# A change to a kernel

A Trainium2 kernel in raw Bass. Each change is traced through the code before it is run; then its result is given, and at the end why.

## The inputs

From the reference program:

~~~python
kernel_name = 'mk_seq_preln_d1_jaxref_r8_f4f777'
_drawn_inputs = setup_inputs
def setup_inputs(seed: int=0):
    np.random.seed(seed)
    _w = jnp.asarray
    def _L0_attn_setup():
        import jax, jax.numpy as jnp
        import numpy as np
        import math
        D = 128
        H = 16
        HEAD_D = D // H
        T = 256
        B = 4
        key = jax.random.key(seed)
        k1, k2, k3 = jax.random.split(key, 3)
        x = jax.random.normal(k1, (B, T, D), dtype=jnp.float32)
        w_attn = jax.random.normal(k2, (D, D + 2 * HEAD_D), dtype=jnp.float32) * (1.0 / math.sqrt(D))
        w_proj = jax.random.normal(k3, (D, D), dtype=jnp.float32) * (1.0 / math.sqrt(D))
        return {'x': x, 'w_attn': w_attn, 'w_proj': w_proj}
    _L0_attn_in = _L0_attn_setup()
    def _L0_ffn_setup():
        import jax, jax.numpy as jnp
        import numpy as np
        DIM = 128
        HEADS = 8
        NUM_EXPERTS = 8192
        NUM_KEYS = 32
        DIM_KEY = 64
        TOPK = 16
        def _rmsnorm(v, g):
            scale = jnp.sqrt(jnp.asarray(v.shape[-1], v.dtype))
            n = jnp.maximum(jnp.linalg.norm(v, axis=-1, keepdims=True), 1e-12)
            return v / n * g * scale
        key = jax.random.key(seed)
        ks = jax.random.split(key, 6)
        B, N = (2, 64)
        x = jax.random.normal(ks[0], (B, N, DIM), dtype=jnp.float32)
        gamma = jnp.ones((DIM,), dtype=jnp.float32)
        wq = jax.random.normal(ks[1], (2 * HEADS * DIM_KEY, DIM), dtype=jnp.float32) * 0.02
        keys = jax.random.normal(ks[2], (HEADS, NUM_KEYS, 2, DIM_KEY), dtype=jnp.float32) * 0.02
        table_down = jax.random.normal(ks[3], (NUM_EXPERTS, DIM), dtype=jnp.float32) * 0.02
        table_up = jax.random.normal(ks[4], (NUM_EXPERTS, DIM), dtype=jnp.float32) * 0.02
        return {'x': x, 'gamma': gamma, 'wq': wq, 'keys': keys, 'table_down': table_down, 'table_up': table_up}
    _L0_ffn_in = _L0_ffn_setup()
    _d = {'L0_attn_x': _L0_attn_in['x'], 'L0_attn_w_attn': _L0_attn_in['w_attn'], 'L0_attn_w_proj': _L0_attn_in['w_proj'], 'L0_ffn_gamma': _L0_ffn_in['gamma'], 'L0_ffn_wq': _L0_ffn_in['wq'], 'L0_ffn_keys': _L0_ffn_in['keys'], 'L0_ffn_table_down': _L0_ffn_in['table_down'], 'L0_ffn_table_up': _L0_ffn_in['table_up']}
    _x0 = _d['L0_attn_x']
    _d['L0_attn_x'] = jax.random.normal(jax.random.fold_in(jax.random.key(seed), 1), (16, 256, 128), dtype=_x0.dtype)
    del _x0
    return _d
def setup_inputs(seed=0):
    import zlib
    import numpy as np
    out = dict(_drawn_inputs(seed))
    spreads = {'L0_ffn_gamma': (1.0, 0.6)}
    factors = {'L0_ffn_wq': 8.0, 'L0_ffn_keys': 8.0, 'L0_ffn_table_down': 8.0, 'L0_ffn_table_up': 8.0}
    for name, (base, spread) in spreads.items():
        noise = np.random.default_rng([zlib.crc32(name.encode()), seed]).standard_normal(out[name].shape)
        drawn = base * np.exp(spread * noise) if base else spread * noise
        out[name] = jnp.asarray(drawn.astype(out[name].dtype))
    for name, factor in factors.items():
        out[name] = (out[name] * factor).astype(out[name].dtype)
    return out
~~~

## The kernel

This version passes the check below. Parts that the changes do not touch are left out, as marked.

~~~python
import concourse.bass as bass
from concourse import mybir
from contextlib import ExitStack
FP32 = mybir.dt.float32
BF16 = mybir.dt.bfloat16
FP16 = mybir.dt.float16
ALU = mybir.AluOpType
ACT = mybir.ActivationFunctionType
AX = mybir.AxisListType
P = 128
BATCHES, T, D = 16, 256, 128
TILES = T // P
H, HD = 16, 8
FH, KEYS, DK = 8, 32, 64
EXPERTS = KEYS * KEYS
CH = EXPERTS // P
TOPK = 16
LISTS = 2 * FH
LN_EPS = 1e-5
MASKED = -float(2 ** 100)
LOWEST = -3.0e38
SIM_PEAK = float(2 ** 15)
Q_PIECE = (0, 0, 0, 1, 1, 2)
K_PIECE = (0, 1, 2, 0, 1, 0)
STACK = len(Q_PIECE) * HD
PAIR_BLOCKS = ((0, 1, 16), (1, 1, 8), (2, 2, 5), (4, 4, 3), (8, 8, 1))
PAIRS = sum(na * nb for _, na, nb in PAIR_BLOCKS)
BANK = 512
MAX_STEPS = 12
def later(batch):
    return not isinstance(batch, int) or batch > 0
def held(eng, value):
    return value if isinstance(value, int) else eng.to_reg(value)
def build(nc, x, w_attn, w_proj, gamma, wq, keys, down, up, consts, out):
    ctx = ExitStack()
    with ctx:
        def sb(name, shape, dt=FP32):
            return ctx.enter_context(nc.sbuf_tensor(name, shape, dt))
        raised = {}
        def signal(name, per_batch=1):
            sem = ctx.enter_context(nc.semaphore(name))
            raised[sem] = per_batch
            return sem
        def at(sem, batch, n):
            return batch * raised[sem] + n
        def every(sem, batch):
            return at(sem, batch, raised[sem])
        y_scratch = nc.dram_tensor("y_scratch", (2 * HD, H, T), FP32, kind="Internal").ap()
        q_scratch = nc.dram_tensor("q_scratch", (P, 3, T), BF16, kind="Internal").ap()
        SEL = P + 4 * BANK + T
# ... lines 51 to 80 left out
        late_scores = sb("late_scores", [P, H, T], BF16)
        halves = [sb("halves", [P, H, TILES, P], BF16)]
# ... lines 83 to 131 left out
        score = [ctx.enter_context(nc.psum_tensor(f"score{n}", [P, EXPERTS], FP32)) for n in range(2)]
        att = [ctx.enter_context(nc.psum_tensor(f"att{n}", [P, BANK], FP32)) for n in range(2)]
        misc = [ctx.enter_context(nc.psum_tensor(f"misc{n}", [P, BANK], FP32)) for n in range(2)]
# ... lines 135 to 151 left out
        qk_rest_made = signal("qk_rest_made")
        qk_middle = signal("qk_middle")
        qk_low = signal("qk_low")
        v_next_made = signal("v_next_made")
# ... lines 156 to 158 left out
        max_kept = signal("max_kept", MAX_STEPS)
        max_step = signal("max_step", 6)
        max_tp = signal("max_tp")
        max_t_made = signal("max_t_made")
# ... lines 163 to 187 left out
        piece_t_made = signal("piece_t_made", 2)
        hidden = signal("hidden", 2)
        act_made = signal("act_made", 2)
        SELECT = 3 * LISTS + len(PAIR_BLOCKS) + 1 + 3 * FH + 1
# ... lines 192 to 200 left out
        prob_made = signal("prob_made", TILES * FH)
# ... lines 202 to 205 left out
        gated = signal("gated", 2)
# ... lines 207 to 210 left out
        def schedule(eng, prologue, iteration):
            prologue()
            iteration(0, d=False, f=True, a=True, p=True)
            with eng.Fori(1, BATCHES - 2) as i:
                iteration(i, d=True, f=True, a=True, p=True)
            iteration(BATCHES - 2, d=True, f=True, a=True, p=False)
            iteration(BATCHES - 1, d=True, f=True, a=False, p=False)
            iteration(BATCHES, d=True, f=False, a=False, p=False)
# ... lines 219 to 300 left out
            def iteration(i, d, f, a, p):
                if p:
                    load_x(i + 2)
                if a:
                    load_residual(i + 1)
                    place_max_row(i + 1)
                    spread_weighed(i + 1)
                if d:
                    store(i - 1)
                if p:
                    stack_pieces(i + 2)
# ... lines 312 to 314 left out
        def _(eng):
# ... lines 316 to 320 left out
            def qk_low_piece(b):
                eng.wait_ge(qk_middle, every(qk_middle, b))
                if later(b):
                    eng.wait_ge(stack_in, at(stack_in, b, 0))
                    eng.wait_ge(scratch_in, at(scratch_in, b, 0))
                eng.tensor_tensor(qk_piece[:, 2, :], qk_rest[:, :], qk_piece[:, 1, :],
                                  ALU.subtract).then_inc(qk_low, 1)
            def scale(b):
                eng.wait_ge(ln2_step, every(ln2_step, b))
                if later(b):
                    eng.wait_ge(xn_made, at(xn_made, b, 0))
                eng.tensor_tensor(scale2[:, :], bounded[:, :], half_neg[:, :], ALU.pow).then_inc(scale2_made, 1)
            def sim_low_piece(b, j):
                eng.wait_ge(sim_high, at(sim_high, b, j + 1))
                if later(b):
                    eng.wait_ge(piece_tp, at(piece_tp, b, 0))
                v = sim[:, j, :].rearrange("p (h k) -> p h k", h=FH)
                eng.tensor_tensor(pieces[:, j, :, 1, :], v, pieces[:, j, :, 0, :],
                                  ALU.subtract).then_inc(sim_low, 1)
            def add_head(b, j, h):
                eng.wait_ge(prob_masked, at(prob_masked, b, j * FH + h + 1))
                if h == 1:
                    if later(b):
                        eng.wait_ge(acc_tp, at(acc_tp, b, 0))
                    so_far = prob[:, j * FH, :]
                else:
                    eng.wait_ge(acc_added, at(acc_added, b, j * (FH - 1) + h - 1))
                    so_far = acc[:, j, :]
                eng.tensor_tensor(acc[:, j, :], so_far, prob[:, j * FH + h, :], ALU.add).then_inc(acc_added, 1)
# ... lines 350 to 364 left out
            def iteration(i, d, f, a, p):
                if p:
                    rstd(i + 2)
                if f:
                    add_head(i, 0, 1)
                    add_head(i, 0, 2)
                if p:
                    qk_low_piece(i + 2)
                if f:
                    add_head(i, 0, 3)
                if a:
                    scale(i + 1)
                if f:
                    add_head(i, 0, 4)
                    add_head(i, 0, 5)
                    add_head(i, 0, 6)
                if a:
                    sim_low_piece(i + 1, 0)
                    sim_low_piece(i + 1, 1)
                if f:
                    add_head(i, 0, 7)
                    for h in range(1, FH):
                        add_head(i, 1, h)
            schedule(eng, prologue, iteration)
        @block.scalar
        def _(eng):
            def xhat_back(b):
                eng.wait_ge(xhat_tp, every(xhat_tp, b))
                if later(b):
                    eng.wait_ge(v_made, at(v_made, b, 0))
                eng.activation(xhat_t[:, :], misc[0][:, 0:T], ACT.Copy).then_inc(xhat_t_made, 1)
            def qk_high_piece(b):
                eng.wait_ge(qk_made, every(qk_made, b))
                if later(b):
                    eng.wait_ge(stack_in, at(stack_in, b, 0))
                    eng.wait_ge(scratch_in, at(scratch_in, b, 0))
                eng.activation(qk_piece[:, 0, :], misc[1][:, :], ACT.Copy).then_inc(qk_high, 1)
            def qk_middle_piece(b):
                eng.wait_ge(qk_rest_made, every(qk_rest_made, b))
                eng.activation(qk_piece[:, 1, :], qk_rest[:, :], ACT.Copy).then_inc(qk_middle, 1)
            def v_back(b):
                eng.wait_ge(v_made, every(v_made, b))
                if later(b):
                    eng.wait_ge(v_copied, at(v_copied, b, 0))
                eng.activation(v_next[:, :, :], misc[0][:, 0:TILES * HD].rearrange("p (j e) -> p j e", e=HD),
                               ACT.Copy).then_inc(v_next_made, 1)
            def copy_v(b):
                if later(b):
                    eng.wait_ge(av_made, at(av_made, b, 0))
                else:
                    eng.wait_ge(setup_pool, 4)
                eng.wait_ge(v_next_made, every(v_next_made, b))
                eng.activation(v_cols[:, :, 0:HD], v_next[:, :, :], ACT.Copy).then_inc(v_copied, 1)
            def max_scores_back(b, u):
                eng.wait_ge(max_scores, at(max_scores, b, u + 1))
                if u == 0 and later(b):
                    eng.wait_ge(max_step, at(max_step, b, 0))
                if u < 4:
                    dst = halves[0][:, 4 * u:4 * u + 4, 0, :]
                    src = att[u % 2][:, :].rearrange("p (h k) -> p h k", h=4)
                else:
                    dst = late_scores[:, 2 * (u - 4):2 * (u - 3), :].rearrange("p h k -> p (h k)")
                    src = att[u % 2][:, :]
                eng.activation(dst, src, ACT.Copy).then_inc(max_kept, 1)
            def max_back(b):
                eng.wait_ge(max_tp, every(max_tp, b))
                if later(b):
                    eng.wait_ge(max_row_in, at(max_row_in, b, 0))
                eng.activation(max_t[:, :], misc[0][0:H * TILES, 0:P], ACT.Copy).then_inc(max_t_made, 1)
            def att_exp(b, u):
                if u == 0 and later(b):
                    eng.wait_ge(av_made, at(av_made, b, 0))
                eng.wait_ge(att_scores, at(att_scores, b, u + 1))
                if u < 8:
                    dst = probs0[:, 2 * u:2 * u + 2, :].rearrange("p h t -> p (h t)")
                else:
                    dst = probs1[:, 4 * (u - 8):4 * (u - 7), :].rearrange("p h t -> p (h t)")
                eng.activation(dst, att[u % 2][:, :], ACT.Exp, scale=float(HD) ** -0.5).then_inc(att_probs, 1)
            def weighed_back(b):
                eng.wait_ge(av_made, every(av_made, b))
                if later(b):
                    eng.wait_ge(av_stored, at(av_stored, b, 0))
                for n in range(2):
                    eng.activation(weighed[:, n, :], att[n][:, :], ACT.Copy).then_inc(av_kept, 1)
            def copy_x2(b):
                eng.wait_ge(x2_made, every(x2_made, b))
                if later(b):
                    eng.wait_ge(fin_made, at(fin_made, b, 0))
                eng.activation(x2_kept[:, :, :], x2[:, :, :], ACT.Copy).then_inc(x2_copied, 1)
            def xn_back(b):
                eng.wait_ge(xn_tp, every(xn_tp, b))
                if later(b):
                    eng.wait_ge(hidden, at(hidden, b, 0))
                    eng.wait_ge(sim_made, at(sim_made, b, 0))
                eng.activation(xn_t[:, :], misc[0][:, 0:T], ACT.Copy).then_inc(xn_t_made, 1)
            def sim_back(b, j):
                eng.wait_ge(sim_made, at(sim_made, b, j + 1))
                if later(b):
                    eng.wait_ge(select_step, at(select_step, b, 0))
                    eng.wait_ge(sim_low, at(sim_low, b, 0))
                eng.activation(sim[:, j, :], misc[1 - j][:, :], ACT.Copy).then_inc(sim_kept, 1)
                eng.wait_ge(sim_kept, at(sim_kept, b, j + 1))
                if later(b):
                    eng.wait_ge(piece_tp, at(piece_tp, b, 0))
                v = sim[:, j, :].rearrange("p (h k) -> p h k", h=FH)
                eng.activation(pieces[:, j, :, 0, :], v, ACT.Copy).then_inc(sim_high, 1)
            def pieces_back(b, j):
                eng.wait_ge(piece_tp, at(piece_tp, b, j + 1))
                if later(b):
                    eng.wait_ge(scores_made, at(scores_made, b, 0))
                eng.activation(pieces_t[:, j, :, :].rearrange("p h t -> p (h t)"),
                               misc[j][:, :].bitcast(FP16), ACT.Copy).then_inc(piece_t_made, 1)
            def activate(b, n):
                eng.wait_ge(hidden, at(hidden, b, n + 1))
                if later(b):
                    eng.wait_ge(gated, at(gated, b, 0))
                eng.activation(act_t[:, 4 * n:4 * n + 4, :].rearrange("p c t -> p (c t)"),
                               score[n][:, :], ACT.Gelu).then_inc(act_made, 1)
            def best_exp(b, j):
                eng.wait_ge(shifted_made, at(shifted_made, b, j + 1))
                if not later(b):
                    eng.wait_ge(unit_step, 6)
                eng.activation(exps[:, j, :, :].rearrange("p h k -> p (h k)"),
                               shifted[:, j, :, :].rearrange("p h k -> p (h k)"), ACT.Exp,
                               scale=unit[:, :]).then_inc(exps_made, 1)
            def log_sum(b, j):
                eng.wait_ge(total_made, at(total_made, b, j + 1))
                eng.activation(log_total[:, j, :], total[:, j, :], ACT.Ln).then_inc(log_made, 1)
            def threshold(b, j):
                eng.wait_ge(cut_arg_made, at(cut_arg_made, b, j + 1))
                eng.activation(cut_prob[:, j, :], cut_arg[:, j, :], ACT.Exp).then_inc(cut_prob_made, 1)
            def pair_probs(b, j, h):
                g = j * FH + h
                eng.wait_ge(scores_made, at(scores_made, b, g + 1))
                if later(b):
                    eng.wait_ge(acc_added, at(acc_added, b - 1, j * (FH - 1) + max(h, 1)))
                elif g == 0:
                    eng.wait_ge(setup_dve, 3)
                    eng.wait_ge(norms_made, 1)
                eng.activation(prob[:, g, :], score[g % 2][:, :], ACT.Exp, bias=neg_lse[:, j, h:h + 1],
                               scale=unit[:, :]).then_inc(prob_made, 1)
            def prologue():
                xhat_back(0)
# ... lines 508 to 524 left out
            def iteration(i, d, f, a, p):
                if a:
                    copy_v(i + 1)
                    for u in range(MAX_STEPS):
                        max_scores_back(i + 1, u)
                if f:
                    pieces_back(i, 0)
                    pieces_back(i, 1)
                    best_exp(i, 0)
                if a:
                    max_back(i + 1)
                if f:
                    log_sum(i, 0)
                    threshold(i, 0)
                if a:
                    for u in range(MAX_STEPS):
                        att_exp(i + 1, u)
                if p:
                    xhat_back(i + 2)
                if f:
                    activate(i, 0)
                    activate(i, 1)
                if a:
                    weighed_back(i + 1)
                if p:
                    qk_high_piece(i + 2)
                    v_back(i + 2)
                if f:
                    copy_x2(i)
                    pair_probs(i, 0, 0)
                    pair_probs(i, 0, 1)
                    best_exp(i, 1)
                    pair_probs(i, 0, 2)
                if p:
                    qk_middle_piece(i + 2)
                if f:
                    pair_probs(i, 0, 3)
                    log_sum(i, 1)
                    pair_probs(i, 0, 4)
                    pair_probs(i, 0, 5)
                    threshold(i, 1)
                    pair_probs(i, 0, 6)
                    pair_probs(i, 0, 7)
                    pair_probs(i, 1, 0)
                    pair_probs(i, 1, 1)
                if a:
                    xn_back(i + 1)
                if f:
                    pair_probs(i, 1, 2)
                    pair_probs(i, 1, 3)
                if a:
                    sim_back(i + 1, 0)
                    sim_back(i + 1, 1)
                if f:
                    for h in range(4, FH):
                        pair_probs(i, 1, h)
            schedule(eng, prologue, iteration)
        @block.vector
        def _(eng):
# ... lines 584 to 597 left out
            def make_xhat(b):
                eng.wait_ge(rstd1_made, every(rstd1_made, b))
                eng.wait_ge(ln1_step, every(ln1_step, b))
                if later(b):
                    eng.wait_ge(xhat_tp, at(xhat_tp, b, 0))
                for j in range(TILES):
                    eng.tensor_scalar(xhat[:, j, :], xin[:, j, :], mv1[:, j, 0:1], rstd1[:, j:j + 1],
                                      ALU.subtract, ALU.mult).then_inc(xhat_made, 1)
            def qk_remainder(b):
                eng.wait_ge(qk_high, every(qk_high, b))
                eng.wait_ge(qk_made, every(qk_made, b))
                if later(b):
                    eng.wait_ge(qk_low, at(qk_low, b, 0))
                eng.tensor_tensor(qk_rest[:, :], misc[1][:, :], qk_piece[:, 0, :],
                                  ALU.subtract).then_inc(qk_rest_made, 1)
            def fold_max(b):
                if later(b):
                    eng.wait_ge(max_tp, at(max_tp, b, 0))
                eng.wait_ge(max_kept, every(max_kept, b))
                eng.tensor_tensor(halves[0][:, :, 1, :], late_scores[:, :, 0:P], late_scores[:, :, P:T],
                                  ALU.max).then_inc(max_step, 1)
                for n in range(1, 5):
                    eng.wait_ge(max_step, at(max_step, b, n))
                    wide = halves[n - 1][:, :, :, :].rearrange("p h j k -> p (h j) k")
                    half = wide.shape[2] // 2
                    eng.tensor_tensor(halves[n][:, :, :, :].rearrange("p h j k -> p (h j) k"), wide[:, :, 0:half],
                                      wide[:, :, half:2 * half], ALU.max).then_inc(max_step, 1)
                eng.wait_ge(max_step, at(max_step, b, 5))
                eng.tensor_reduce(neg_max[:, :, :], halves[4][:, :, :, :], AX.X, ALU.max,
                                  negate=True).then_inc(max_step, 1)
            def make_y(b):
                if later(b):
                    eng.wait_ge(proj_made, at(proj_made, b, 0))
                eng.wait_ge(y_loaded, every(y_loaded, b))
                eng.reciprocal(y_t[:, :], y_in[:, 1, :]).then_inc(y_inverse, 1)
                eng.wait_ge(y_inverse, every(y_inverse, b))
                eng.tensor_tensor(y_t[:, :], y_in[:, 0, :], y_t[:, :], ALU.mult).then_inc(y_t_made, 1)
            def make_x2(b):
                eng.wait_ge(proj_made, every(proj_made, b))
                eng.wait_ge(xres_in, every(xres_in, b))
                if later(b):
                    eng.wait_ge(x2_copied, at(x2_copied, b, 0))
                if later(b):
                    eng.wait_ge(xn_made, at(xn_made, b, 0))
                eng.tensor_tensor(x2[:, :, :].rearrange("p j d -> p (j d)"),
                                  xres[:, :, :].rearrange("p j d -> p (j d)"),
                                  att[1][:, 0:TILES * D], ALU.add).then_inc(x2_made, 1)
                eng.wait_ge(x2_made, every(x2_made, b))
                if later(b):
                    eng.wait_ge(scale2_made, at(scale2_made, b, 0))
                for j in range(TILES):
                    eng.bn_stats(stat2[:, j, :], x2[:, j, :]).then_inc(ln2_step, 1)
                value = held(eng, at(ln2_step, b, TILES))
                eng.wait_ge(setup_dve, 1)
                eng.wait_ge(ln2_step, value)
                for j in range(TILES):
                    eng.bn_aggr(mv2[:, j, :], stat2[:, j, :]).then_inc(ln2_step, 1)
                eng.wait_ge(ln2_step, at(ln2_step, b, 2 * TILES))
                eng.tensor_scalar(bounded[:, :], mv2[:, :, 1], LN_EPS, 1e-24 / D, ALU.add,
                                  ALU.mult).then_inc(ln2_step, 1)
                eng.wait_ge(ln2_step, at(ln2_step, b, 2 * TILES + 1))
                eng.tensor_tensor(bounded[:, :], mv2[:, :, 1], bounded[:, :], ALU.max).then_inc(ln2_step, 1)
            def make_xn(b):
                eng.wait_ge(scale2_made, every(scale2_made, b))
                eng.wait_ge(ln2_step, every(ln2_step, b))
                if later(b):
                    eng.wait_ge(xn_tp, at(xn_tp, b, 0))
                for j in range(TILES):
                    eng.tensor_scalar(xn[:, j, :], x2[:, j, :], mv2[:, j, 0:1], scale2[:, j:j + 1],
                                      ALU.subtract, ALU.mult).then_inc(xn_made, 1)
            def select(b, j):
# ... lines 669 to 673 left out
                for l in range(LISTS):
                    eng.max(top[:, l, 0:8], keys_of[l]).then_inc(select_step, 1)
                for half in range(2):
                    value = held(eng, at(select_step, b, n + (half + 1) * LISTS // 2))
# ... lines 678 to 729 left out
            def sum_best(b, j):
                eng.wait_ge(exps_made, at(exps_made, b, j + 1))
                eng.tensor_reduce(total[:, j, :], exps[:, j, :, :], AX.X, ALU.add).then_inc(total_made, 1)
            def log_sum_exp(b, j):
                if later(b):
                    eng.wait_ge(prob_made, at(prob_made, b, 0))
                eng.wait_ge(log_made, at(log_made, b, j + 1))
                eng.scalar_tensor_tensor(neg_lse[:, j, :], best[:, j, :, 0], neg_unit[:, :],
                                         log_total[:, j, :], ALU.mult, ALU.subtract).then_inc(lse_step, 1)
                eng.wait_ge(select_step, at(select_step, b, (j + 1) * SELECT))
                eng.wait_ge(lse_step, at(lse_step, b, j + 1))
                eng.scalar_tensor_tensor(cut_arg[:, j, :], cut[:, j, :], unit[:, :],
                                         neg_lse[:, j, :], ALU.mult, ALU.add).then_inc(cut_arg_made, 1)
            def mask(b, j, h):
                g = j * FH + h
                if h == 0:
                    eng.wait_ge(cut_prob_made, at(cut_prob_made, b, j + 1))
                eng.wait_ge(prob_made, at(prob_made, b, g + 1))
                eng.scalar_tensor_tensor(prob[:, g, :], prob[:, g, :], cut_prob[:, j, h:h + 1], prob[:, g, :],
                                         ALU.is_ge, ALU.mult).then_inc(prob_masked, 1)
            def gate(b, j):
                eng.wait_ge(act_made, every(act_made, b))
                if later(b):
                    eng.wait_ge(down_made, at(down_made, b, 0))
                eng.wait_ge(acc_tp, at(acc_tp, b, j + 1))
                toks = slice(j * P, (j + 1) * P)
                eng.tensor_tensor(gated_t[:, :, toks], score[j][:, :].rearrange("p (c t) -> p c t", t=P),
                                  act_t[:, :, toks], ALU.mult).then_inc(gated, 1)
            def finish(b):
                eng.wait_ge(down_made, every(down_made, b))
                eng.wait_ge(x2_copied, every(x2_copied, b))
                if later(b):
                    eng.wait_ge(out_stored, at(out_stored, b, 0))
                eng.tensor_tensor(fin[:, :, :].rearrange("p j d -> p (j d)"),
                                  x2_kept[:, :, :].rearrange("p j d -> p (j d)"),
                                  att[0][:, 0:TILES * D], ALU.add).then_inc(fin_made, 1)
            def prologue():
# ... lines 767 to 781 left out
                eng.wait_ge(norms_made, 1)
                eng.tensor_reduce(unit[:, :], score[0][:, 0:BANK], AX.X, ALU.max).then_inc(unit_step, 1)
                eng.wait_ge(unit_step, 2)
                eng.tensor_scalar(unit[:, :], unit[:, :], 1e-30, D / SIM_PEAK ** 2, ALU.max,
# ... lines 786 to 788 left out
                eng.reciprocal(unit[:, :], unit_inv[:, :]).then_inc(unit_step, 1)
                eng.wait_ge(unit_step, 5)
                eng.tensor_scalar(neg_unit[:, :], unit[:, :], -1.0, None, ALU.mult).then_inc(unit_step, 1)
                fold_max(0)
                qk_remainder(1)
                make_y(0)
                make_x2(0)
                make_xn(0)
            def iteration(i, d, f, a, p):
                if f:
                    select(i, 0)
                if a:
                    fold_max(i + 1)
                if f:
                    sum_best(i, 0)
                if d:
                    gate(i - 1, 0)
                    gate(i - 1, 1)
                if p:
                    ln1(i + 2)
                if f:
                    log_sum_exp(i, 0)
                if p:
                    make_xhat(i + 2)
                if f:
                    select(i, 1)
                if p:
                    qk_remainder(i + 2)
                if d:
                    finish(i - 1)
                if f:
                    mask(i, 0, 0)
                    mask(i, 0, 1)
                    sum_best(i, 1)
                    mask(i, 0, 2)
                    mask(i, 0, 3)
                    mask(i, 0, 4)
                    log_sum_exp(i, 1)
                if a:
                    make_y(i + 1)
                if f:
                    mask(i, 0, 5)
                if a:
                    make_x2(i + 1)
                if f:
                    mask(i, 0, 6)
                    mask(i, 0, 7)
                    mask(i, 1, 0)
                if a:
                    make_xn(i + 1)
                if f:
                    for h in range(1, FH):
                        mask(i, 1, h)
            schedule(eng, prologue, iteration)
        @block.tensor
        def _(eng):
# ... lines 845 to 854 left out
            def xhat_transpose(b, reader, of_batch):
                eng.wait_ge(xhat_made, every(xhat_made, b))
                eng.wait_ge(reader, every(reader, of_batch))
                two_transposes(misc[0], xhat, xhat_tp)
            def project_qkv(b, reader, of_batch):
# ... lines 860 to 867 left out
                ins.then_inc(v_made, 1)
            def scores_for_max(b, u):
                if u == 0:
                    if later(b):
                        eng.wait_ge(av_kept, at(av_kept, b, 0))
                    if not isinstance(b, int) or b >= 2:
                        eng.wait_ge(prob_masked, at(prob_masked, b - 2, 1))
                    eng.wait_ge(stack_in, every(stack_in, b))
                elif u == 1:
                    if later(b):
                        eng.wait_ge(x2_made, at(x2_made, b, 0))
                else:
                    eng.wait_ge(max_kept, at(max_kept, b, u - 1))
                bank = att[u % 2]
                nh, nk, h0, j = (4, P, 4 * u, 0) if u < 4 else (2, T, 2 * (u - 4), 1)
                eng.matmul(bank[:, :], ident_bf, mask_q0 if j == 0 else mask_q1, start=True, stop=False)
                for n in range(nh):
                    ins = eng.matmul(bank[:, n * nk:(n + 1) * nk], q_stack[0:STACK, h0 + n, j * P:(j + 1) * P],
                                     k_stack[0:STACK, 0:nk], start=False, stop=n == nh - 1)
                ins.then_inc(max_scores, 1)
            def max_transpose(b):
                eng.wait_ge(max_step, every(max_step, b))
                if later(b):
                    eng.wait_ge(piece_t_made, at(piece_t_made, b - 1, 1))
                else:
                    eng.wait_ge(xhat_t_made, at(xhat_t_made, b + 1, 1))
                eng.transpose(misc[0][0:H * TILES, 0:P], neg_max[:, :, :].rearrange("p h j -> p (h j)"),
                              ident[:, :]).then_inc(max_tp, 1)
            def scores_for_probs(b, u):
                if u == 0:
                    eng.wait_ge(max_row_in, every(max_row_in, b))
                    if not later(b):
                        eng.wait_ge(ones_in, 16)
                if u < 2:
                    eng.wait_ge(max_kept, every(max_kept, b))
                else:
                    eng.wait_ge(att_probs, at(att_probs, b, u - 1))
                bank = att[u % 2]
                if u < 8:
                    m, k, q = mask_t0, k_stack[:, 0:P], q_stack[:, 2 * u:2 * u + 2, :]
                else:
                    m, k, q = mask_t1, k_stack[:, P:T], q_stack[:, 4 * (u - 8):4 * (u - 7), P:T]
                eng.matmul(bank[:, :], ident_bf, m, start=True, stop=False)
                eng.matmul(bank[:, :], k, q, start=False, stop=True).then_inc(att_scores, 1)
            def weigh_values(b):
                eng.wait_ge(v_copied, every(v_copied, b))
                eng.wait_ge(att_probs, every(att_probs, b))
                for n in range(2):
                    for g in range(4):
                        h = 4 * g + 2 * n
                        eng.matmul(att[n][32 * g:32 * g + 32, :], v_cols[:, 0, :], probs0[:, h:h + 2, :],
                                   start=True, stop=False)
                    for g in range(4):
                        h = 4 * g + 2 * n
                        late = att[n][32 * g:32 * g + 32, :].rearrange("p (h t) -> p h t", t=T)[:, :, P:T]
                        ins = eng.matmul(late, v_cols[:, 1, :], probs1[:, h:h + 2, :], start=False, stop=True)
                ins.then_inc(av_made, 1)
            def project_y(b):
                eng.wait_ge(y_t_made, every(y_t_made, b))
                for j in range(TILES):
                    ins = eng.matmul(att[1][:, j * D:(j + 1) * D], y_t[:, j * P:(j + 1) * P], wp[:, :],
                                     start=True, stop=True)
                ins.then_inc(proj_made, 1)
            def xn_transpose(b, reader, of_batch):
                eng.wait_ge(xn_made, every(xn_made, b))
                eng.wait_ge(reader, every(reader, of_batch))
                two_transposes(misc[0], xn, xn_tp)
            def key_scores(b, reader, of_batch):
                eng.wait_ge(reader, every(reader, of_batch))
                eng.wait_ge(xn_t_made, every(xn_t_made, b))
                for j in range(TILES):
                    eng.matmul(misc[1 - j][:, :], xn_t[:, j * P:(j + 1) * P], wkey[:, :],
                               start=True, stop=True).then_inc(sim_made, 1)
            def hidden_chunks(b, n):
                if later(b):
                    eng.wait_ge(gated, at(gated, b - 1, n + 1))
                for c in range(4 * n, 4 * n + 4):
                    ins = eng.matmul(score[n][:, (c % 4) * T:(c % 4 + 1) * T], wdt[:, c * P:(c + 1) * P],
                                     xn_t[:, :], start=True, stop=True)
                ins.then_inc(hidden, 1)
            def piece_transposes(b, j):
                eng.wait_ge(sim_kept, every(sim_kept, b))
                eng.wait_ge(sim_low, at(sim_low, b, j + 1))
                dst = misc[j][:, :].bitcast(FP16)
                for h in range(FH):
                    ins = eng.transpose(dst[:, h * P:(h + 1) * P],
                                        pieces[:, j, h, :, :].rearrange("p s k -> p (s k)"), ident_h[:, :])
                ins.then_inc(piece_tp, 1)
            def pair_scores(b, j, h):
                g = j * FH + h
                if h == 0:
                    eng.wait_ge(piece_t_made, at(piece_t_made, b, j + 1))
                if g < 2:
                    eng.wait_ge(act_made, at(act_made, b, g + 1))
                else:
                    eng.wait_ge(prob_made, at(prob_made, b, g - 1))
                for half in range(2):
                    cols = slice(half * BANK, (half + 1) * BANK)
                    ins = eng.matmul(score[g % 2][:, cols], pieces_t[:, j, h, :], sel[:, cols],
                                     start=True, stop=True)
                ins.then_inc(scores_made, 1)
            def acc_transposes(b, j):
                eng.wait_ge(prob_made, at(prob_made, b, TILES * FH - 1 + j))
                eng.wait_ge(acc_added, at(acc_added, b, (FH - 1) * (j + 1)))
                for c in range(CH):
                    ins = eng.transpose(score[j][:, c * P:(c + 1) * P], acc[:, j, c * P:(c + 1) * P], ident[:, :])
                ins.then_inc(acc_tp, 1)
            def expert_output(b, a):
                if a:
                    eng.wait_ge(av_kept, at(av_kept, b + 2, 1))
                else:
                    eng.wait_ge(fin_made, every(fin_made, b - 1))
                eng.wait_ge(gated, every(gated, b))
                for j in range(TILES):
                    for c in range(CH):
                        ins = eng.matmul(att[0][:, j * D:(j + 1) * D], gated_t[:, c, j * P:(j + 1) * P],
                                         wu[:, c, :], start=c == 0, stop=c == CH - 1)
                ins.then_inc(down_made, 1)
# ... lines 986 to 1005 left out
                key_scores(0, qk_rest_made, 1)
            def iteration(i, d, f, a, p):
                if a:
                    for u in range(MAX_STEPS):
                        scores_for_max(i + 1, u)
                if f:
                    piece_transposes(i, 0)
                    piece_transposes(i, 1)
                if d:
                    acc_transposes(i - 1, 0)
                if a:
                    max_transpose(i + 1)
                if d:
                    acc_transposes(i - 1, 1)
                if a:
                    for u in range(0, 6):
                        scores_for_probs(i + 1, u)
                if f:
                    hidden_chunks(i, 0)
                if a:
                    for u in range(6, MAX_STEPS):
                        scores_for_probs(i + 1, u)
                if f:
                    hidden_chunks(i, 1)
                if p:
                    xhat_transpose(i + 2, max_t_made, i + 1)
                if a:
                    weigh_values(i + 1)
                if p:
                    project_qkv(i + 2, piece_t_made, i)
                if f:
                    pair_scores(i, 0, 0)
                    pair_scores(i, 0, 1)
                if d:
                    expert_output(i - 1, a)
                if f:
                    for h in range(2, 7):
                        pair_scores(i, 0, h)
                if a:
                    project_y(i + 1)
                if f:
                    pair_scores(i, 0, 7)
                    pair_scores(i, 1, 0)
                    pair_scores(i, 1, 1)
                    pair_scores(i, 1, 2)
                if a:
                    if p:
                        xn_transpose(i + 1, v_next_made, i + 2)
                    else:
                        xn_transpose(i + 1, max_t_made, i + 1)
                if f:
                    pair_scores(i, 1, 3)
                    pair_scores(i, 1, 4)
                if a:
                    if p:
                        key_scores(i + 1, qk_rest_made, i + 2)
                    else:
                        key_scores(i + 1, piece_t_made, i)
                if f:
                    for h in range(5, FH):
                        pair_scores(i, 1, h)
            schedule(eng, prologue, iteration)
def constants():
# ... lines 1069 to 1073 left out
    masks = [np.tile(tri, (1, 4)), np.tile(np.hstack([none, tri]), (1, 2)),
             np.tile(np.hstack([tri.T, none]), (1, 2)), np.tile(tri.T, (1, 4))]
# ... lines 1076 to 1079 left out
def kernel(L0_attn_x, L0_attn_w_attn, L0_attn_w_proj, L0_ffn_gamma, L0_ffn_wq, L0_ffn_keys,
# ... lines 1081 to 1097 left out
    args = [nc.dram_tensor(n, a.shape, mybir.dt.from_np(a.dtype), kind="ExternalInput").ap()
            for n, a in arrays.items()]
    out = nc.dram_tensor("out", (BATCHES, T, D), FP32, kind="ExternalOutput").ap()
# ... lines 1101 to 1104 left out
~~~

## The check

Each version is built for the chip and then run in the instruction-level simulator with its race detector on. The run must end, and the outputs must be finite and agree with the reference within bounds. A version can fail by a data race, a semaphore race, a deadlock, NaN or inf, wrong values, a read of memory that it has not written, or a refusal by the build. The simulator fills memory that was never written with NaN and refuses most reads of bytes that still belong to an earlier tile.

## Change 1, to the kernel above

~~~diff
--- before.py
+++ after.py
@@ -371,19 +371,18 @@
                 if p:
                     qk_low_piece(i + 2)
                 if f:
-                    add_head(i, 0, 3)
+                    for h in range(3, 7):
+                        add_head(i, 0, h)
                 if a:
                     scale(i + 1)
                 if f:
-                    add_head(i, 0, 4)
-                    add_head(i, 0, 5)
-                    add_head(i, 0, 6)
+                    add_head(i, 0, 7)
+                    add_head(i, 1, 1)
                 if a:
                     sim_low_piece(i + 1, 0)
                     sim_low_piece(i + 1, 1)
                 if f:
-                    add_head(i, 0, 7)
-                    for h in range(1, FH):
+                    for h in range(2, FH):
                         add_head(i, 1, h)
             schedule(eng, prologue, iteration)
         @block.scalar
@@ -525,58 +524,78 @@
             def iteration(i, d, f, a, p):
                 if a:
                     copy_v(i + 1)
-                    for u in range(MAX_STEPS):
+                    for u in range(6):
                         max_scores_back(i + 1, u)
                 if f:
                     pieces_back(i, 0)
                     pieces_back(i, 1)
+                if a:
+                    for u in range(6, MAX_STEPS):
+                        max_scores_back(i + 1, u)
+                if f:
                     best_exp(i, 0)
+                    log_sum(i, 0)
                 if a:
                     max_back(i + 1)
                 if f:
-                    log_sum(i, 0)
                     threshold(i, 0)
-                if a:
-                    for u in range(MAX_STEPS):
-                        att_exp(i + 1, u)
+                    pair_probs(i, 0, 0)
+                    pair_probs(i, 0, 1)
+                if a:
+                    att_exp(i + 1, 0)
+                    att_exp(i + 1, 1)
+                if f:
+                    pair_probs(i, 0, 2)
+                if a:
+                    att_exp(i + 1, 2)
+                    att_exp(i + 1, 3)
                 if p:
                     xhat_back(i + 2)
                 if f:
-                    activate(i, 0)
-                    activate(i, 1)
-                if a:
-                    weighed_back(i + 1)
+                    pair_probs(i, 0, 3)
+                if a:
+                    att_exp(i + 1, 4)
+                    att_exp(i + 1, 5)
+                if f:
+                    pair_probs(i, 0, 4)
+                if a:
+                    att_exp(i + 1, 6)
+                    att_exp(i + 1, 7)
                 if p:
                     qk_high_piece(i + 2)
                     v_back(i + 2)
                 if f:
-                    copy_x2(i)
-                    pair_probs(i, 0, 0)
-                    pair_probs(i, 0, 1)
+                    pair_probs(i, 0, 5)
+                if a:
+                    for u in range(8, MAX_STEPS):
+                        att_exp(i + 1, u)
+                if f:
                     best_exp(i, 1)
-                    pair_probs(i, 0, 2)
+                    pair_probs(i, 0, 6)
+                if a:
+                    weighed_back(i + 1)
+                if f:
+                    pair_probs(i, 0, 7)
+                    activate(i, 0)
+                    activate(i, 1)
+                    log_sum(i, 1)
                 if p:
                     qk_middle_piece(i + 2)
                 if f:
-                    pair_probs(i, 0, 3)
-                    log_sum(i, 1)
-                    pair_probs(i, 0, 4)
-                    pair_probs(i, 0, 5)
+                    copy_x2(i)
                     threshold(i, 1)
-                    pair_probs(i, 0, 6)
-                    pair_probs(i, 0, 7)
-                    pair_probs(i, 1, 0)
-                    pair_probs(i, 1, 1)
+                    for h in range(3):
+                        pair_probs(i, 1, h)
                 if a:
                     xn_back(i + 1)
                 if f:
-                    pair_probs(i, 1, 2)
                     pair_probs(i, 1, 3)
+                    pair_probs(i, 1, 4)
                 if a:
                     sim_back(i + 1, 0)
                     sim_back(i + 1, 1)
                 if f:
-                    for h in range(4, FH):
+                    for h in range(5, FH):
                         pair_probs(i, 1, h)
             schedule(eng, prologue, iteration)
         @block.vector
@@ -610,19 +629,22 @@
                     eng.wait_ge(qk_low, at(qk_low, b, 0))
                 eng.tensor_tensor(qk_rest[:, :], misc[1][:, :], qk_piece[:, 0, :],
                                   ALU.subtract).then_inc(qk_rest_made, 1)
-            def fold_max(b):
-                if later(b):
-                    eng.wait_ge(max_tp, at(max_tp, b, 0))
-                eng.wait_ge(max_kept, every(max_kept, b))
-                eng.tensor_tensor(halves[0][:, :, 1, :], late_scores[:, :, 0:P], late_scores[:, :, P:T],
-                                  ALU.max).then_inc(max_step, 1)
-                for n in range(1, 5):
+            def fold_max(b, first, last):
+                if first == 0:
+                    eng.wait_ge(max_kept, every(max_kept, b))
+                    eng.tensor_tensor(halves[0][:, :, 1, :], late_scores[:, :, 0:P], late_scores[:, :, P:T],
+                                      ALU.max).then_inc(max_step, 1)
+                for n in range(max(first, 1), min(last, 5)):
                     eng.wait_ge(max_step, at(max_step, b, n))
                     wide = halves[n - 1][:, :, :, :].rearrange("p h j k -> p (h j) k")
                     half = wide.shape[2] // 2
                     eng.tensor_tensor(halves[n][:, :, :, :].rearrange("p h j k -> p (h j) k"), wide[:, :, 0:half],
                                       wide[:, :, half:2 * half], ALU.max).then_inc(max_step, 1)
+                if last < 6:
+                    return
                 eng.wait_ge(max_step, at(max_step, b, 5))
+                if later(b):
+                    eng.wait_ge(max_tp, at(max_tp, b, 0))
                 eng.tensor_reduce(neg_max[:, :, :], halves[4][:, :, :, :], AX.X, ALU.max,
                                   negate=True).then_inc(max_step, 1)
             def make_y(b):
@@ -789,7 +811,7 @@
                 eng.reciprocal(unit[:, :], unit_inv[:, :]).then_inc(unit_step, 1)
                 eng.wait_ge(unit_step, 5)
                 eng.tensor_scalar(neg_unit[:, :], unit[:, :], -1.0, None, ALU.mult).then_inc(unit_step, 1)
-                fold_max(0)
+                fold_max(0, 0, 6)
                 qk_remainder(1)
                 make_y(0)
                 make_x2(0)
@@ -798,41 +820,43 @@
                 if f:
                     select(i, 0)
                 if a:
-                    fold_max(i + 1)
+                    fold_max(i + 1, 0, 1)
                 if f:
                     sum_best(i, 0)
+                if a:
+                    fold_max(i + 1, 1, 6)
+                if f:
+                    log_sum_exp(i, 0)
                 if d:
                     gate(i - 1, 0)
                     gate(i - 1, 1)
                 if p:
                     ln1(i + 2)
-                if f:
-                    log_sum_exp(i, 0)
-                if p:
                     make_xhat(i + 2)
                 if f:
                     select(i, 1)
+                    mask(i, 0, 0)
+                    mask(i, 0, 1)
+                    mask(i, 0, 2)
                 if p:
                     qk_remainder(i + 2)
+                if f:
+                    sum_best(i, 1)
+                    mask(i, 0, 3)
+                    mask(i, 0, 4)
+                    mask(i, 0, 5)
                 if d:
                     finish(i - 1)
                 if f:
-                    mask(i, 0, 0)
-                    mask(i, 0, 1)
-                    sum_best(i, 1)
-                    mask(i, 0, 2)
-                    mask(i, 0, 3)
-                    mask(i, 0, 4)
+                    mask(i, 0, 6)
+                if a:
+                    make_y(i + 1)
+                if f:
+                    mask(i, 0, 7)
+                if a:
+                    make_x2(i + 1)
+                if f:
                     log_sum_exp(i, 1)
-                if a:
-                    make_y(i + 1)
-                if f:
-                    mask(i, 0, 5)
-                if a:
-                    make_x2(i + 1)
-                if f:
-                    mask(i, 0, 6)
-                    mask(i, 0, 7)
                     mask(i, 1, 0)
                 if a:
                     make_xn(i + 1)
@@ -939,8 +963,7 @@
                     eng.matmul(misc[1 - j][:, :], xn_t[:, j * P:(j + 1) * P], wkey[:, :],
                                start=True, stop=True).then_inc(sim_made, 1)
             def hidden_chunks(b, n):
-                if later(b):
-                    eng.wait_ge(gated, at(gated, b - 1, n + 1))
+                eng.wait_ge(prob_made, at(prob_made, b, FH - 1 + n))
                 for c in range(4 * n, 4 * n + 4):
                     ins = eng.matmul(score[n][:, (c % 4) * T:(c % 4 + 1) * T], wdt[:, c * P:(c + 1) * P],
                                      xn_t[:, :], start=True, stop=True)
@@ -958,7 +981,10 @@
                 if h == 0:
                     eng.wait_ge(piece_t_made, at(piece_t_made, b, j + 1))
                 if g < 2:
-                    eng.wait_ge(act_made, at(act_made, b, g + 1))
+                    if later(b):
+                        eng.wait_ge(gated, at(gated, b - 1, g + 1))
+                elif FH <= g < FH + 2:
+                    eng.wait_ge(act_made, at(act_made, b, g - FH + 1))
                 else:
                     eng.wait_ge(prob_made, at(prob_made, b, g - 1))
                 for half in range(2):
@@ -1006,61 +1032,74 @@
                 key_scores(0, qk_rest_made, 1)
             def iteration(i, d, f, a, p):
                 if a:
-                    for u in range(MAX_STEPS):
+                    for u in range(6):
                         scores_for_max(i + 1, u)
                 if f:
                     piece_transposes(i, 0)
                     piece_transposes(i, 1)
+                if a:
+                    for u in range(6, MAX_STEPS):
+                        scores_for_max(i + 1, u)
                 if d:
                     acc_transposes(i - 1, 0)
                 if a:
                     max_transpose(i + 1)
+                if f:
+                    pair_scores(i, 0, 0)
                 if d:
                     acc_transposes(i - 1, 1)
-                if a:
-                    for u in range(0, 6):
-                        scores_for_probs(i + 1, u)
-                if f:
-                    hidden_chunks(i, 0)
-                if a:
-                    for u in range(6, MAX_STEPS):
-                        scores_for_probs(i + 1, u)
-                if f:
-                    hidden_chunks(i, 1)
+                if f:
+                    pair_scores(i, 0, 1)
+                if a:
+                    scores_for_probs(i + 1, 0)
+                    scores_for_probs(i + 1, 1)
+                if f:
+                    pair_scores(i, 0, 2)
+                if a:
+                    scores_for_probs(i + 1, 2)
+                    scores_for_probs(i + 1, 3)
                 if p:
                     xhat_transpose(i + 2, max_t_made, i + 1)
-                if a:
-                    weigh_values(i + 1)
+                if f:
+                    pair_scores(i, 0, 3)
+                if a:
+                    scores_for_probs(i + 1, 4)
+                    scores_for_probs(i + 1, 5)
+                if f:
+                    pair_scores(i, 0, 4)
+                if a:
+                    scores_for_probs(i + 1, 6)
+                    scores_for_probs(i + 1, 7)
                 if p:
                     project_qkv(i + 2, piece_t_made, i)
                 if f:
-                    pair_scores(i, 0, 0)
-                    pair_scores(i, 0, 1)
+                    pair_scores(i, 0, 5)
+                if a:
+                    for u in range(8, MAX_STEPS):
+                        scores_for_probs(i + 1, u)
+                if f:
+                    pair_scores(i, 0, 6)
+                if a:
+                    weigh_values(i + 1)
+                if f:
+                    pair_scores(i, 0, 7)
                 if d:
                     expert_output(i - 1, a)
                 if f:
-                    for h in range(2, 7):
-                        pair_scores(i, 0, h)
+                    hidden_chunks(i, 0)
+                    hidden_chunks(i, 1)
                 if a:
                     project_y(i + 1)
                 if f:
-                    pair_scores(i, 0, 7)
-                    pair_scores(i, 1, 0)
-                    pair_scores(i, 1, 1)
-                    pair_scores(i, 1, 2)
-                if a:
-                    if p:
-                        xn_transpose(i + 1, v_next_made, i + 2)
-                    else:
-                        xn_transpose(i + 1, max_t_made, i + 1)
+                    for h in range(3):
+                        pair_scores(i, 1, h)
+                if a:
+                    xn_transpose(i + 1, v_next_made if p else max_t_made, i + 2 if p else i + 1)
                 if f:
                     pair_scores(i, 1, 3)
                     pair_scores(i, 1, 4)
                 if a:
-                    if p:
-                        key_scores(i + 1, qk_rest_made, i + 2)
-                    else:
-                        key_scores(i + 1, piece_t_made, i)
+                    key_scores(i + 1, qk_rest_made if p else piece_t_made, i + 2 if p else i)
                 if f:
                     for h in range(5, FH):
                         pair_scores(i, 1, h)
~~~

### Trace

1. Hunks in order.
- Pool: `add_head(i,0,3..6)` before `scale(i+1)`, then (0,7) and (1,1) before the two `sim_low_piece` calls. Buffers `acc`, `prob`; semaphore `acc_added`.
- ACT: max copies split 6/6. `log_sum(i,0)` moves before `max_back`. `pair_probs(i,0,*)` interleaves with `att_exp`. `activate` and `copy_x2` move behind head 7.
- DVE `fold_max(b, first, last)`: split in two, and its `max_tp` wait moves to the reduce. Buffers `halves`, `neg_max`.
- DVE order: `log_sum_exp(i,0)` before the gates, masks earlier, `finish(i-1)` after mask (0,5), `log_sum_exp(i,1)` after `make_x2`.
- PE `hidden_chunks` waits on `prob_made` 7+n. `pair_scores` waits on `gated` for g<2 and on `act_made` for g=8,9. Banks `score0/1`.
- PE order: matches the new ACT order; two calls are written as conditionals.

2. `fold_max` counts. Call (0,1): one increment, `range(1,1)` is empty, then `return`. Call (1,6): `range(1,5)` gives four, and the reduce gives the sixth. Prologue (0,6): six. All match `signal("max_step", 6)`, and waits n=1..5 meet the right stages.

3. Does the moved `max_tp` wait expose `halves` or `late_scores`? `max_scores_back(b,0)` waits `max_step` at 6b, so every previous fold is complete before ACT writes. The first new fold waits `max_kept` 12(b+1), which follows from it. `neg_max` is read only by the PE transpose in the printed lines, and its write still waits `max_tp` b. Closed.

4. Score banks, middle trip i=5.
- `acc_transposes(4,0)` writes score0 after `prob_made` 64+15=79, which is g=14, the last score0 reader. `gate(4,0)` reads it and raises `gated` to 9.
- `pair_scores(5,0,0)` waits `gated` 8+1=9, then writes score0.
- `acc_transposes(4,1)` waits `prob_made` 80 and writes score1. `gate(4,1)` gives `gated` 10, and `pair_scores(5,0,1)` waits for 10.
- g=2..7 wait `prob_made` 80+g-1, the reader two heads back.
- `hidden_chunks(5,0)` waits 80+7=87: g=6, last on score0. n=1 waits 88: g=7, last on score1.
- g=8 waits `act_made` 11 and g=9 waits 12, each the reader of its own bank. g=10 waits `prob_made` 89, which is g=8's read.
All score banks are covered.

5. Batch 0: `pair_scores(0,0,0)` has no `gated` wait. Can it hit the prologue read of `score[0][:, 0:BANK]`? PE has passed `max_transpose(1)`, needing `max_step` of batch 1 from DVE after its prologue, and needs `piece_t_made` from ACT after its prologue. The loading of `sel` and `wdt` sits in left-out lines; no printed PE function waits on them directly. Closed as far as printed.

6. Does `act_t` survive? `activate(5,0)` waits `gated` 10, both gates of batch 4. `gate(5,*)` waits `act_made` 12. `xn_t` is overwritten by `xn_back(6)` only after `hidden` 12 and `sim_made` 12. Both hold.

7. `finish` moved behind masks. `scores_for_max(b,0)` waits `prob_masked, at(prob_masked, b - 2, 1)`, which formerly stood for the preceding `finish`. Now mask (0,0) comes before it. Take `scores_for_max(6,0)` in trip 5: it waits for mask (4,0,0), while `finish(3)` in trip 4, reading att0, follows mask (4,0,5). Does that open an att0 race?

8. Another chain must be sought. In trip 4, `copy_x2(4)` waits `fin_made, at(fin_made, b, 0)`, hence `finish(3)`. `make_x2(5)` waits `x2_copied` for batch 4. `make_xn(5)` follows it through `ln2_step` and `scale2_made`, and PE `xn_transpose(5,...)` waits `xn_made`. PE passes that before trip 5's `scores_for_max(6,0)`. So explicit semaphores order the read of att0 before the write. The stale wait is harmless. Trip 15 has a=False and no score matmul; `expert_output(14)` waits `fin_made` of 13.

9. Other att0/att1 users. `expert_output(i-1)` waits `av_kept` of i+1 at 1, `weighed_back`'s att0 read. `project_y` writes att1 after `y_t_made`, which comes through `y_loaded`; the spread is left out and unchanged. `scores_for_max` u=1 waits `x2_made`. PE and ACT emit S0 S1 / E0 E1 and so on in the same sequence, and u≥2 waits `att_probs` u-1.

10. misc banks. `max_transpose(i+1)` waits `piece_t_made` (i,1), misc0's reader. `xhat_transpose` waits `max_t_made`. `project_qkv` gets `piece_t_made` i (body partly left out). `xn_transpose` waits `v_next_made`. `key_scores` waits `qk_rest_made` and `xn_t_made`. With p=False the conditionals give `max_t_made, i+1` and `piece_t_made, i`, the same arguments as before.

11. Scalar state. `pair_probs` has no wait on `neg_lse`. `threshold(i,0)` stands before head (0,0) and waits `cut_arg_made`, which follows the `lse_step` wait. `threshold(i,1)` likewise precedes (1,0). `log_sum_exp(i,1)` writes slice 1 only after `prob_made` 16i. `mask(i,1,0)` waits `cut_prob_made` 2. `prob` slots are reused after `acc_added` of b-1. Covered.

12. Deadlock, start of the trip. `fold_max(i+1,0,1)` needs 12 copies; ACT issues them before `best_exp(i,0)`, and PE before `acc_transposes`. `sum_best(i,0)` needs `best_exp`; `log_sum` needs `sum_best`; the remaining folds follow `sum_best`; `max_back` needs them. `log_sum_exp(i,0)` needs only `log_sum`. Then `gate(i-1,0)`, `pair_scores(0,0)`, `acc_transposes(i-1,1)`, `gate(i-1,1)`, `pair_scores(0,1)`: a line, not a ring. `xhat_back` needs `make_xhat`, which needs pool's `rstd`, first in its stream.

13. Deadlock, middle. `qk_remainder` waits `qk_high` behind E7; ACT to there needs no mask. `best_exp(i,1)` needs `select(i,1)`, already ahead of the masks. `finish(i-1)` needs `expert_output`, after head 7, which needs `prob_made` 6 and `weighed_back`. Sync places `spread_weighed` before `store(i-1)`, so `make_y` does not wait on a blocked store. `copy_x2(i)` needs `finish(i-1)`, earlier on DVE than `make_x2(i+1)`. `log_sum(i,1)` needs `sum_best(i,1)`, also earlier. `project_y` follows `hidden_chunks`, which needs only heads 6 and 7.

14. Deadlock, end. `threshold(i,1)` needs `log_sum_exp(i,1)`, behind `make_x2`; `copy_x2` stands before `threshold`. `make_xn` needs `scale(i+1)`, behind pool heads 3..6, whose masks are issued earlier. Pool's `qk_low_piece` needs `qk_middle_piece`, before `copy_x2`. Head (1,1) needs mask (1,1) after `make_xn`; `scale` comes first. PE's `xn_transpose` stands after (1,2), ACT's `xn_back` after head (1,2); `key_scores` and `sim_back` come after (1,4) on both. Trips 0, 14, 15 and 16 remove whole groups and leave the same order.

15. Engines, operands and shapes are unchanged; only waits gain register arithmetic inside the loop, with no printed limit. The riskiest access is `scores_for_max(i+1,0)` over att0 after the delayed `finish(i-2)`. It is closed by `fin_made` in `copy_x2`, then `x2_copied` and `xn_made`. The forecast is a pass, with the left-out bodies as residual risk.

Verdict before the run: it passes the check (chance of passing: 88 in 100).

### Result

The version passed the check.

## Why change 1 passed

A near version deadlocked:

~~~text
DeadlockException: Deadlock detected!
simulate(): machine quiescent with 19 timeline(s) still parked — deadlock:
  Core 0: ACT waits for DVE, DVE waits for ACT.
  The program has branches, so an instruction said to be still to come may never run.
  Core 0: ACT is stuck at I-920 (Activation, kernel.py:452): fin_made (Sem172) is 0 and must be >= 1. DVE I-2141 (TensorTensor, kernel.py:785) would add 1, but comes 16 instructions after I-2109, where DVE is stuck; 3 more instructions wou
~~~

From that version to this one:

~~~diff
--- before.py
+++ after.py
@@ -540,5 +540,4 @@
                 if f:
                     threshold(i, 0)
-                    copy_x2(i)
                     pair_probs(i, 0, 0)
                     pair_probs(i, 0, 1)
@@ -584,4 +583,5 @@
                     qk_middle_piece(i + 2)
                 if f:
+                    copy_x2(i)
                     threshold(i, 1)
                     for h in range(3):
@@ -1084,8 +1084,9 @@
                 if f:
                     pair_scores(i, 0, 7)
+                if d:
+                    expert_output(i - 1, a)
+                if f:
                     hidden_chunks(i, 0)
                     hidden_chunks(i, 1)
-                if d:
-                    expert_output(i - 1, a)
                 if a:
                     project_y(i + 1)
~~~

The easiest place to break is where ACT's `copy_x2` sits relative to head 0. `copy_x2(b)` waits `fin_made, at(fin_made, b, 0)`, so batch 1 needs `finish(0)`. On DVE, this change puts `mask(i, 0, 0)` to `mask(i, 0, 5)` before `finish(i - 1)`, and each mask waits for its own `prob_made`. ACT must therefore issue heads 0 to 5 before `copy_x2`. Here all eight heads of tile 0 come first, and `copy_x2` stands just before `threshold(i, 1)`. It is also early enough for `make_x2(i + 1)`, which waits `x2_copied`.

The near version put `copy_x2(i)` before `pair_probs(i, 0, 0)`. In trip 1 ACT parks on `fin_made` 0, needing 1, as the message says. DVE is stuck at I-2109, 16 instructions before the finish I-2141 by the message's count. That is likely `mask(1, 0, 0)`, waiting for `prob_made` 17 from the head behind `copy_x2`.

The rule comes from the code's waits with each engine's program order. Moving `expert_output` is not what frees it: it stood behind `pair_scores(i, 0, 2)`, which waits `prob_made` 16i+1, in both versions. Its move alone was not run.

The delayed `finish` also leaves the old `prob_masked` wait in `scores_for_max` too weak. The chain `fin_made`, `x2_copied`, `xn_made` protects att0.

On a chip. No chip run of this version is shown, and a pass in the simulator leaves that open.

The trace in hindsight. Steps 13 and 14 decided it: they place `finish(i-1)` before `make_x2(i+1)`, and `copy_x2` before `threshold(i,1)`. Steps 1 and 7 note that `finish(i-1)` stands behind mask (0,5), but the consequence that the near version violates was left unwritten: `copy_x2` must follow heads 0 to 5. Steps 7 and 8 close the att0 doubt, and the recount agrees: `copy_x2(4)` waits `fin_made` 4, thus `finish(3)`. Step 4's values 79, 80, 87, 88, 89 and 9 to 12 recount correctly. Steps 5, 9, 10 and 12 rest partly on left-out bodies (constant loads, `spread_weighed`, `project_qkv`, `rstd`). The pass settles those doubts for the simulator run only.

To carry over. When a reorder puts per-head masks before a consumer such as `finish` on one engine, check that the producer engine issues those heads before any instruction that waits for that consumer. Then check that every wait that used to imply the consumer's completion still has another chain behind it.
